# A change to a kernel

A Trainium2 kernel in raw Bass. Each change is traced through the code before it is run; then its result is given, and at the end why.

## The inputs

From the reference program:

~~~python
kernel_name = 'mk_gnn_ffn_d2_gnn_r32_b5c84f'
~~~

The reference program's inputs, by name, type and shape:

~~~text
x: float32 [10000, 512]
src: int32 [5000]
dst: int32 [5000]
edge_type_2: int32 [5000]
edge_weight1: float32 [5000, 1]
L0_gnn_basis1: float32 [30, 512, 512]
L0_gnn_att1: float32 [2, 30]
L0_gnn_gate_w1: float32 [2, 512, 1]
L0_gnn_root1: float32 [512, 512]
L0_gnn_bias1: float32 [512]
L0_gnn_basis2: float32 [30, 512, 512]
L0_gnn_att2: float32 [2, 30]
L0_gnn_gate_w2: float32 [2, 512, 1]
L0_gnn_root2: float32 [512, 512]
L0_gnn_bias2: float32 [512]
L0_ffn_gate_w: float32 [512, 16]
L0_ffn_w1: float32 [16, 512, 64]
L0_ffn_b1: float32 [16, 64]
L0_ffn_w2: float32 [16, 64, 512]
L0_ffn_b2: float32 [16, 512]
L0_ffn_sw1: float32 [512, 64]
L0_ffn_sb1: float32 [64]
L0_ffn_sw2: float32 [64, 512]
L0_ffn_sb2: float32 [512]
L1_gnn_eps: float32 [4]
L1_gnn_We: float32 [4, 1, 512]
L1_gnn_be: float32 [4, 512]
L1_gnn_W1: float32 [4, 512, 512]
L1_gnn_b1: float32 [4, 512]
L1_gnn_gamma: float32 [4, 512]
L1_gnn_beta: float32 [4, 512]
L1_gnn_W2: float32 [4, 512, 512]
L1_gnn_b2: float32 [4, 512]
L1_ffn_w_up: float32 [64, 512]
L1_ffn_w_down: float32 [512, 64]
~~~

## The kernel

This version passes the check below. Parts that the changes do not touch are left out, as marked.

~~~python
import concourse.bass as bass
from concourse import mybir
from concourse.alu_op_type import AluOpType as ALU
from contextlib import ExitStack, contextmanager
F32, F32R, BF16 = mybir.dt.float32, mybir.dt.float32r, mybir.dt.bfloat16
I32, U32 = mybir.dt.int32, mybir.dt.uint32
ACT = mybir.ActivationFunctionType
AX = mybir.AxisListType
P = 128
N, D, E = 10000, 512, 5000
KC = D // P
RELATIONS, BASES = 2, 30
EXPERTS, HID = 16, 64
CAP = 625
LAYERS = 4
GROUP = 256
TILES = GROUP // P
NG = -(-N // GROUP)
REST = N - (NG - 1) * GROUP
# ... lines 20 to 24 left out
def wait(eng, sem, value):
    if not isinstance(value, int) or value > 0:
        eng.wait_ge(sem, value)
def pipeline(eng, stages, count=NG, short_last=True, ways=2):
    deepest = max(lag for lag, _ in stages)
    first = deepest + ways
    turns = (count - int(short_last) - first) // ways
    def peeled(r):
        for lag, step in stages:
# ... lines 34 to 47 left out
        for lag, step in stages:
            if 0 <= r - lag < count:
                step(r - lag)
def wait_apart(eng, sem, value):
    wait(eng, sem, value)
    if not isinstance(value, int):
        eng.nop(nofuse=True)
def tiles_of(last):
    return [(0, REST)] if last else [(t, P) for t in range(TILES)]
def width_of(last):
    return REST if last else GROUP
def rows(dram, g, last):
    if last:
        return dram[g * GROUP:g * GROUP + REST, :].rearrange("(t p) d -> p t d", t=1)
    return dram[bass.ds(g * GROUP, GROUP), :].rearrange("(t p) d -> p t d", p=P)
def part(tile, last):
    return tile[0:REST, 0:1, :] if last else tile[:, :, :]
# ... lines 65 to 86 left out
            def sbuf(n, shape, dt=F32):
                return memory.enter_context(self.nc.sbuf_tensor(f"{name}_{n}", shape, dt))
            def psum(n, shape, dt=F32):
                return memory.enter_context(self.nc.psum_tensor(f"{name}_{n}", shape, dt))
# ... lines 91 to 102 left out
def row_stats(eng, s, g, x, bn, mv, last, negated=None):
# ... lines 104 to 121 left out
HI = 80
# ... lines 123 to 130 left out
EDGE_ROWS, LAST = 64 + ET, 64
# ... lines 132 to 140 left out
        def early_sbuf(n, shape, dt=F32):
# ... lines 142 to 153 left out
SIDE = 64
# ... lines 155 to 157 left out
def front_phase(core, ed, cst, src, dst, kind, weight, rows_in, normed, networks, combined):
    nc = core.nc
    W = 4
# ... lines 161 to 166 left out
    with core.phase("order", names) as (s, sbuf, psum):
# ... lines 168 to 179 left out
        place = [sbuf(f"place{q}", [HI, KEYS, P]) for q in range(W)]
# ... lines 181 to 187 left out
        shift = sbuf("shift", [ET, EDGE_ROWS])
# ... lines 189 to 200 left out
        ld, st = [s[f"ld{q}"] for q in range(W)], [s[f"st{q}"] for q in range(2)]
        HALF = SHARE // 2
# ... lines 203 to 219 left out
        last = lambda g: g == NG - 1
# ... lines 221 to 271 left out
                def load(g):
                    q = g % W
                    wait(eng, s["norm"], g - W + 1)
                    eng.dma_start(part(x[q], last(g)), rows(rows_in, g, last(g))).then_inc(ld[q], 16)
# ... lines 276 to 398 left out
                eng.tensor_scalar(final_i[:, :, :], end[:, :, :], -1.0, None, ALU.add).then_inc(s["place"], 1)
                eng.tensor_tensor(begin_i[:, :, :], end[:, :, :], cnt[:, :, :], ALU.subtract).then_inc(s["place"], 1)
                eng.tensor_scalar(any_[:, :, :], cnt[:, :, :], 0.0, None, ALU.is_gt).then_inc(s["place"], 1)
                eng.wait_ge(s["place"], 1)
                eng.tensor_scalar(to_i[:, :, :], final_i[:, :, :], 7, None, ALU.logical_shift_right).then_inc(s["place"], 1)
                eng.wait_ge(s["place"], 2)
                eng.tensor_scalar(from_i[:, :, :], begin_i[:, :, :], 7, None, ALU.logical_shift_right).then_inc(s["place"], 1)
                eng.wait_ge(s["place"], 5)
                eng.tensor_tensor(apart[:, :, :], to_i[:, :, :], from_i[:, :, :], ALU.not_equal).then_inc(s["place"], 1)
                eng.scalar_tensor_tensor(over[:, :, :], to_i[:, :, :], float(EP), final_i[:, :, :], ALU.add, ALU.subtract).then_inc(s["place"], 1)
                eng.wait_ge(s["place"], 7)
                eng.tensor_tensor(over[:, :, :], over[:, :, :], apart[:, :, :], ALU.mult).then_inc(s["place"], 1)
                eng.wait_ge(s["place"], 8)
                eng.tensor_tensor(over[:, :, :], over[:, :, :], final_i[:, :, :], ALU.add).then_inc(s["place"], 1)
                eng.wait_ge(s["place"], 9)
                eng.scalar_tensor_tensor(apart[:, :, :], over[:, :, :], float(ZERO_ROW), any_[:, :, :], ALU.subtract, ALU.mult).then_inc(s["place"], 1)
# ... lines 415 to 520 left out
        def early_sbuf(n, shape, dt=F32):
            return early.enter_context(nc.sbuf_tensor(f"cst_{n}", shape, dt))
        def sbuf(n, shape, dt=F32):
            return nc.alloc_sbuf_tensor(f"cst_{n}", shape, dt)
        self.half = sbuf("half", [P, KC])
        self.ident = sbuf("ident", [P, P])
        self.ident_b = sbuf("ident_b", [P, P], BF16)
        self.one = early_sbuf("one", [P, 1])
        self.iota = early_sbuf("iota", [P, P])
        self.index = early_sbuf("index", [P, 1])
        self.before = early_sbuf("before", [P, P])
        self.after = early_sbuf("after", [P, P])
        with core.phase("const", "a b") as (s, _, _), nc.Block() as block:
            @block.gpsimd
            def _(eng):
                eng.memset(self.half[:, :], -0.5)
                eng.iota(self.iota[:, :], [[1, P]], base=0, channel_multiplier=0, allow_small_or_imprecise_dtypes=True)
                eng.iota(self.index[:, :], [[1, 1]], base=0, channel_multiplier=1, allow_small_or_imprecise_dtypes=True).then_inc(s["a"], 1)
            @block.vector
            def _(eng):
                eng.wait_ge(s["a"], 1)
                for m, op in ((self.before, ALU.is_lt), (self.after, ALU.is_gt), (self.ident, ALU.is_equal),
                              (self.ident_b, ALU.is_equal)):
                    eng.tensor_scalar(m[:, :], self.iota[:, :], self.index[:, :], None, op)
                eng.memset(self.one[:, :], 1.0)
class Split:
    def __init__(self, s, raw, value, hi, lo):
        self.s, self.raw, self.value, self.hi, self.lo = s, raw, value, hi, lo
    def load(self, eng):
        eng.dma_start(self.raw[:, :, :], self.value).then_inc(self.s["w"], 16)
    def high(self, eng):
        eng.wait_ge(self.s["w"], 16)
        eng.activation(self.hi[:, :, :], self.raw[:, :, :], ACT.Copy).then_inc(self.s["whi"], 1)
    def low(self, eng):
        eng.wait_ge(self.s["whi"], 1)
        eng.tensor_tensor(self.lo[:, :, :], self.raw[:, :, :], self.hi[:, :, :].bitcast(F32), ALU.subtract).then_inc(self.s["wlo"], 1)
def chunked(w):
    return w.rearrange("(c p) n -> p c n", p=P)
def three(eng, out, a_hi, a_lo, b_hi, b_lo, start, stop):
    eng.matmul(out, a_hi, b_hi, start=start, stop=False)
    eng.matmul(out, a_lo, b_hi, start=False, stop=False)
    return eng.matmul(out, a_hi, b_lo, start=False, stop=stop)
def relation_phase(core, cst, ed, table, gate_w, combined, w_hi, w_lo, bias, root):
    nc = core.nc
    W = 4
    names = ("w whi wlo comb gw krow bias none mask ix swg0 swg1 swg2 swg3 z sig copy lo coef ch sel A pth ptl B res H hres "
             "zero bd st0 st1 st2 st3")
    with core.phase("relation", names) as (s, sbuf, psum):
# ... lines 569 to 573 left out
        xh = [sbuf(f"xh{q}", [P, D], F32R) for q in range(W)]
        xl = [sbuf(f"xl{q}", [P, D], F32R) for q in range(W)]
# ... lines 576 to 593 left out
        ga, st = [s[f"swg{q}"] for q in range(W)], [s[f"st{q}"] for q in range(W)]
        def run(eng, *stages):
            pipeline(eng, stages, count=ET, short_last=False, ways=W)
        with nc.Block() as block:
            @block.sync
            def _(eng):
# ... lines 600 to 613 left out
                def store(t):
                    eng.wait_ge(s["res"], t + 1)
                    eng.dma_start(ed.sums[0][t * P:(t + 1) * P, :], res[t % W][:, :]).then_inc(st[t % W], 16)
                    eng.dma_start(borders[t:t + 1, :], res[t % W][0:1, :]).then_inc(st[t % W], 16)
                    eng.dma_start(borders[LAST + t:LAST + t + 1, :], res[t % W][P - 1:P, :]).then_inc(st[t % W], 16)
# ... lines 619 to 631 left out
            def _(eng):
# ... lines 633 to 650 left out
                    eng.tensor_tensor(xl[q][:, :], x[q][:, :], xh[q][:, :].bitcast(F32), ALU.subtract).then_inc(s["lo"], 1)
# ... lines 652 to 666 left out
                def low(t, h, q, last):
                    eng.wait_ge(s["pth"], t + 1)
                    eng.tensor_tensor(ptl[q % 2][:, :, :, :], A[q % 2][:, :, :, :], pth[q % 2][:, :, :, :].bitcast(F32),
                                      ALU.subtract).then_inc(s["ptl"], 1)
# ... lines 671 to 684 left out
            def _(eng):
# ... lines 686 to 692 left out
                def high(t, h, q, last):
                    eng.wait_ge(s["A"], t + 1)
                    wait(eng, s["B"], t - 1)
                    eng.activation(pth[q % 2][:, :, :, :], A[q % 2][:, :, :, :], ACT.Copy).then_inc(s["pth"], 1)
# ... lines 697 to 721 left out
def root_phase(core, cst, ed, rows_in, root, half, rows_out, skip=None, normed=None, attr=None):
    nc = core.nc
    fin = skip is not None
    R, S = 4, 3
# ... lines 726 to 728 left out
    with core.phase("root", names) as (s, sbuf, psum):
        xin = [sbuf(f"xin{q}", [P, TILES, D]) for q in range(R)]
        agg = [sbuf(f"agg{q}", [P, TILES, D]) for q in range(R)]
        skp = [sbuf(f"skp{q}", [P, TILES, D]) for q in range(R)] if fin else None
        xh = [sbuf(f"xh{q}", [P, KC, GROUP], F32R) for q in range(2)]
        xl = [sbuf(f"xl{q}", [P, KC, GROUP], F32R) for q in range(2)]
# ... lines 735 to 738 left out
        T = [psum(f"T{q}", [P, KC, GROUP]) for q in range(2)]
        O = [psum(f"O{q}", [P, TILES, D]) for q in range(2)]
        ld, lx = [s[f"ld{q}"] for q in range(R)], [s[f"lx{q}"] for q in range(R)]
# ... lines 742 to 748 left out
        st, sn = [s[f"st{q}"] for q in range(S)], [s[f"sn{q}"] for q in range(S)]
        last = lambda g: g == NG - 1
        uses = lambda q: len(range(q, NG, S))
        with nc.Block() as block:
            @block.sync
            def _(eng):
                def load(g):
# ... lines 756 to 774 left out
            def _(eng):
                def turn_rows(g):
# ... lines 777 to 782 left out
                def product(g):
                    q = g % 2
                    eng.wait_ge(s["lo"], g + 1)
                    wait(eng, s["ya" if fin else "y"], g - 1)
                    for t, n in tiles_of(last(g)):
                        ts = slice(t * P, t * P + n)
                        for c in range(KC):
                            m = three(eng, O[q][0:n, t, :], xh[q][:, c, ts], xl[q][:, c, ts], root_hi[:, c, :], root_lo[:, c, :],
                                      c == 0, c == KC - 1)
                    m.then_inc(s["M"], 1)
                static_pipeline([(0, turn_rows), (1, product)], NG)
            @block.gpsimd
            def _(eng):
                def gather(g):
                    q = g % R
                    wait(eng, s["ya" if fin else "y"], g - R + 1)
                    for t, n in tiles_of(last(g)):
                        j = g * TILES + t
                        eng.indirect_dma_start(agg[q][0:n, t, :], None, ed.sums[0],
                                               bass.IndirectOffsetOnAxis(ap=ed.where[0][0:n, j:j + 1], axis=0)).then_inc(ga[q][t], 16)
                def rstd(g):
                    q = g % S
                    n, k = (REST, 1) if last(g) else (P, TILES)
# ... lines 806 to 809 left out
                static_pipeline([(0, gather)] + ([(R - 1, rstd)] if fin else []), NG)
            @block.scalar
            def _(eng):
                def high(g):
                    split_hi(eng, s, g, g % 2, last(g), T, xh)
                def finish(g):
                    q = g % S
                    eng.wait_ge(s["y"], g + 1)
                    if not fin:
                        eng.activation(part(y[q], last(g)), part(y[q], last(g)), ACT.Relu).then_inc(s["r"], 1)
                        eng.wait_ge(s["r"], g + 1)
                    eng.dma_start(rows(rows_out, g, last(g)), part(y[q], last(g))).then_inc(st[q], 16)
                def norm(g):
# ... lines 823 to 825 left out
                    for t, n in tiles_of(last(g)):
                        m = eng.activation(nrm[q][0:n, t, :], y[q][0:n, t, :], ACT.Identity, bias=nb[q][0:n, t:t + 1], scale=rs[q][0:n, t:t + 1])
                    m.then_inc(s["norm"], 1)
                    eng.wait_ge(s["norm"], g + 1)
                    eng.dma_start(rows(normed, g, last(g)), part(nrm[q], last(g))).then_inc(sn[q], 16)
                static_pipeline([(0, high), (2, finish)] + ([(3, norm)] if fin else []), NG)
# ... lines 832 to 836 left out
            def _(eng):
                def low(g):
                    split_lo(eng, s, g, g % 2, last(g), T, xh, xl)
                def total(g):
                    q, p, o = g % S, g % R, last(g)
                    eng.wait_ge(s["M"], g + 1)
                    for t, _ in tiles_of(o):
                        eng.wait_ge(ga[p][t], (g // R + 1) * 16)
                    wait(eng, st[q], g // S * 16)
                    if not fin:
                        eng.tensor_tensor(part(y[q], o), part(O[g % 2], o), part(agg[p], o), ALU.add).then_inc(s["y"], 1)
                        return
                    wait(eng, s["norm"], g - S + 1)
                    eng.tensor_tensor(part(y[q], o), part(O[g % 2], o), part(agg[p], o), ALU.add).then_inc(s["ya"], 1)
                    eng.wait_ge(lx[p], (g // R + 1) * 16)
                    eng.wait_ge(s["ya"], g + 1)
                    eng.tensor_tensor(part(y[q], o), part(y[q], o), part(skp[p], o), ALU.add).then_inc(s["y"], 1)
# ... lines 854 to 857 left out
                if attr:
                    eng.wait_ge(s["attr"], 32)
                    for j in range(2):
                        eng.tensor_copy(a_hi[j][:, :], a_in[j][:, :]).then_inc(s["at"], 1)
                    for j in range(2):
                        eng.wait_ge(s["at"], j + 1)
                        eng.tensor_tensor(a_lo[j][:, :], a_in[j][:, :], a_hi[j][:, :].bitcast(F32), ALU.subtract).then_inc(s["al"], 1)
                    eng.wait_ge(s["krow"], 16)
                static_pipeline([(0, low), (1, total)] + ([(0, selection)] if attr else []), NG)
def turn(eng, s, g, h, q, last, ready, x, T, ident):
    eng.wait_ge(ready[q], (h + 1) * 16)
    wait(eng, s["lo"], g - 1)
    for t, n in tiles_of(last):
        for c in range(KC):
            m = eng.transpose(T[q][:, c, t * P:t * P + n], x[q][0:n, t, c * P:(c + 1) * P], ident[0:n, 0:n])
    m.then_inc(s["T"], 1)
def split_hi(eng, s, g, q, last, T, xh):
    w = width_of(last)
    eng.wait_ge(s["T"], g + 1)
    wait(eng, s["M"], g - 1)
    eng.activation(xh[q][:, :, 0:w], T[q][:, :, 0:w], ACT.Copy).then_inc(s["hi"], 1)
def split_lo(eng, s, g, q, last, T, xh, xl):
    w = width_of(last)
    eng.wait_ge(s["hi"], g + 1)
    eng.tensor_tensor(xl[q][:, :, 0:w], T[q][:, :, 0:w], xh[q][:, :, 0:w].bitcast(F32), ALU.subtract).then_inc(s["lo"], 1)
SUB = P // EXPERTS
SUB_BITS = SUB.bit_length() - 1
LINE = N // SUB
TPE = 5
SL = CAP // TPE
ST = EXPERTS * TPE
# ... lines 889 to 1056 stand in the diff
    with core.phase("select", names) as (s, sbuf, psum):
        p = sbuf("p", [P, LINE])
        same = sbuf("same", [P, P])
        prior = sbuf("prior", [P, P])
        grp = sbuf("grp", [P, P])
        grp_i = sbuf("grp_i", [P, P], I32)
        own_i = sbuf("own_i", [P, 1], I32)
        own = sbuf("own", [P, 1])
        thr = [sbuf(f"thr{q}", [P, 1], I32) for q in range(2)]
        cand = [sbuf(f"cand{q}", [P, 1], I32) for q in range(2)]
        cnt = [sbuf(f"cnt{q}", [P, 1]) for q in range(2)]
        junk = [sbuf(f"junk{q}", [P, LINE]) for q in range(2)]
        gt = sbuf("gt", [P, LINE])
        eq = sbuf("eq", [P, LINE])
        scan = sbuf("scan", [P, LINE])
        need = sbuf("need", [P, 2])
        before = sbuf("before", [P, 1])
        last = sbuf("last", [P, LINE // BLOCK])
        two = sbuf("two", [P, 2])
        tot = [psum(f"tot{q}", [P, 1]) for q in range(2)]
        off = psum("off", [P, 2])
        sums = psum("sums", [P, 1])
        with nc.Block() as block:
            @block.sync
            def _(eng):
                eng.dma_start(p[:, :], probs.rearrange("e (k n) -> (e k) n", k=SUB)).then_inc(s["ld"], 16)
                lines = table.rearrange("(a b) w -> a b w", a=P)
# ... lines 1084 to 1090 left out
            def _(eng):
                eng.iota(grp_i[:, :], [[1, P]], base=0, channel_multiplier=0)
                eng.iota(own_i[:, :], [[1, 1]], base=0, channel_multiplier=1).then_inc(s["ibit"], 1)
# ... lines 1094 to 1106 left out
            def _(eng):
# ... lines 1108 to 1110 left out
                eng.memset(thr[0][:, :], 0).then_inc(s["one"], 1)
                eng.wait_ge(s["one"], 1)
                eng.tensor_copy(grp[:, :], grp_i[:, :])
                eng.tensor_copy(own[:, :], own_i[:, :]).then_inc(s["one"], 1)
                eng.wait_ge(s["one"], 2)
                eng.tensor_scalar(same[:, :], grp[:, :], own[:, :], None, ALU.is_equal).then_inc(s["one"], 1)
                eng.wait_ge(s["one"], 3)
                eng.tensor_tensor(prior[:, :], same[:, :], cst.after[:, :], ALU.mult).then_inc(s["blk"], 1)
                eng.wait_ge(s["ld"], 16)
# ... lines 1120 to 1142 left out
                eng.tensor_tensor(need[:, 1:2], need[:, 0:1], off[:, 0:1], ALU.subtract).then_inc(s["need"], 1)
# ... lines 1144 to 1158 left out
def slots_phase(core, table, ends, token, score):
    nc = core.nc
    W = 4
    names = "io r ends cmp blk row ix swr0 swr1 swr2 swr3 cnt put tok"
    with core.phase("slots", names) as (s, sbuf, psum):
# ... lines 1164 to 1179 left out
        def run(eng, *stages):
            pipeline(eng, stages, count=ST, short_last=False, ways=W)
        with nc.Block() as block:
            @block.sync
            def _(eng):
                eng.dma_start(end[:, :, :], ends.partition_broadcast(SL).rearrange("a (e b) -> a e b", e=EXPERTS)).then_inc(s["ends"], 16)
# ... lines 1186 to 1229 left out
def routed_phase(core, cst, rows_in, w1, b1, w2, b2, token, score, routed):
    nc = core.nc
    R = 2
    K = HID + 1
    HALF = SL * TPE // 2 + 2 - SL * TPE // 2 % 2
    names = ("w whi wlo ix T hi lo hm act gh gl one O ev "
             + " ".join(f"swg{i}" for i in range(TPE)) + " " + " ".join(f"sws{i}" for i in range(TPE)))
    with core.phase("routed", names) as (s, sbuf, psum):
        def ring(n, shape, dt=F32):
            return [sbuf(f"{n}{q}", shape, dt) for q in range(R)] * 2
        w1r, w1h, w1l = ring("w1r", [P, KC, HID]), ring("w1h", [P, KC, HID], F32R), ring("w1l", [P, KC, HID], F32R)
        w2r, w2h, w2l = ring("w2r", [K, D]), ring("w2h", [K, D], F32R), ring("w2l", [K, D], F32R)
        b1r = ring("b1r", [HID, 1])
# ... lines 1243 to 1245 left out
        xh, xl = ring("xh", [P, KC, 2 * HALF], F32R), ring("xl", [P, KC, 2 * HALF], F32R)
        act = sbuf("act", [K, 2, HALF])
        gh, gl = sbuf("gh", [K, 2, HALF], F32R), sbuf("gl", [K, 2, HALF], F32R)
        zero = sbuf("zero", [P, KC, 2 * HALF - SL * TPE])
        res = [sbuf(f"res{i}", [SL, D]) for i in range(TPE)]
        T = [psum(f"T{j}", [P, KC, P]) for j in range(3)]
        Hp = psum("Hp", [HID, 2, 512])
        O = [psum(f"O{j}", [SL, D]) for j in range(3)]
        ga, sc_ = [s[f"swg{i}"] for i in range(TPE)], [s[f"sws{i}"] for i in range(TPE)]
        gh_f, gl_f = (v.ap().rearrange("a b n -> a (b n)") for v in (gh, gl))
        def run(eng, *stages):
            pipeline(eng, stages, count=EXPERTS, short_last=False, ways=4)
        def tiles(*stages):
            return [(lag, step(i)) for i in range(TPE) for lag, step in stages]
        def used(i, n):
            return n - 1 if i < 2 else n - 2
        with nc.Block() as block:
            @block.sync
            def _(eng):
                def load(e, h, q, last):
# ... lines 1266 to 1292 left out
            def _(eng):
                def turn_slots(i):
                    def step(e, h, q, last):
# ... lines 1296 to 1302 left out
                def up(e, h, q, last):
# ... lines 1304 to 1312 left out
                def down(i):
                    def step(e, h, q, last):
# ... lines 1315 to 1323 left out
            def _(eng):
# ... lines 1325 to 1329 left out
                def high(e, h, q, last):
                    wait(eng, s["hm"], e - R + 1)
                    for i in range(TPE):
                        eng.wait_ge(s["T"], e * TPE + i + 1)
                        eng.activation(xh[q][:, :, i * SL:(i + 1) * SL], T[i % 3][:, :, 0:SL], ACT.Copy).then_inc(s["hi"], 1)
                def acts(e, h, q, last):
# ... lines 1336 to 1348 left out
            def _(eng):
                def index(e, h, q, last):
                    for i in range(TPE):
                        wait(eng, sc_[i], h * 16)
                    at = slice(e * TPE, e * TPE + TPE) if isinstance(e, int) else bass.ds(e * TPE, TPE)
# ... lines 1354 to 1357 left out
                    eng.tensor_tensor(w1l[q][:, :, :], w1r[q][:, :, :], w1h[q][:, :, :].bitcast(F32), ALU.subtract).then_inc(s["wlo"], 1)
                    eng.wait_ge(s["whi"], e * 2 + 2)
                    eng.tensor_tensor(w2l[q][:, :], w2r[q][:, :], w2h[q][:, :].bitcast(F32), ALU.subtract).then_inc(s["wlo"], 1)
                def low(i):
                    def step(e, h, q, last):
                        cols = slice(i * SL, (i + 1) * SL)
                        eng.wait_ge(s["hi"], e * TPE + i + 1)
                        eng.tensor_tensor(xl[q][:, :, cols], T[i % 3][:, :, 0:SL], xh[q][:, :, cols].bitcast(F32), ALU.subtract).then_inc(s["lo"], 1)
                    return step
                def weigh(i):
                    def step(e, h, q, last):
                        eng.wait_ge(s["ix"], e + 1)
                        wait(eng, sc_[i], e * 16)
                        eng.wait_ge(s["O"], e * TPE + i + 1)
                        eng.tensor_scalar(res[i][:, :], O[i % 3][:, :], sc[q][:, i:i + 1], None, ALU.mult).then_inc(s["ev"], 1)
                    return step
                def low_units(e, h, q, last):
                    eng.wait_ge(s["gh"], e + 1)
                    eng.tensor_tensor(gl[:, :, :], act[:, :, :], gh[:, :, :].bitcast(F32), ALU.subtract).then_inc(s["gl"], 1)
# ... lines 1377 to 1379 left out
def norm_phase(core, src, dst, half):
    nc = core.nc
    W = 4
    with core.phase("norm", "ld0 ld1 ld2 ld3 stats aggr var rstd norm st0 st1 st2 st3") as (s, sbuf, _):
# ... lines 1384 to 1387 left out
        ld, st = ([s[f"{n}{q}"] for q in range(W)] for n in ("ld", "st"))
        with nc.Block() as block:
            @block.sync
            def _(eng):
                def load(g, h, q, last):
                    wait_apart(eng, s["norm"], g - W + 1)
                    eng.dma_start(part(x[q], last), rows(src, g, last)).then_inc(ld[q], 16)
                pipeline(eng, [(0, load)], ways=W)
# ... lines 1396 to 1406 left out
            def _(eng):
                pipeline(eng, [(0, lambda g, h, q, last: row_rstd(eng, s, g, mv[q], half, rs[q], last))], ways=W)
            @block.scalar
            def _(eng):
                def store(g, h, q, last):
                    eng.wait_ge(s["norm"], g + 1)
                    eng.dma_start(rows(dst, g, last), part(y[q], last)).then_inc(st[q], 16)
# ... lines 1414 to 1420 left out
def message_phase(core, ed, table, layer, weight):
    nc = core.nc
    W, R = 4, 8
    CHUNK = 5
# ... lines 1425 to 1436 left out
        X = [psum(f"X{q}", [P, D]) for q in range(2)]
        B = [psum(f"B{q}", [P, D]) for q in range(2)]
        H = psum("H", [ET, D])
        ga, st = [s[f"swg{q}"] for q in range(R)], [s[f"st{q}"] for q in range(W)]
# ... lines 1441 to 1450 left out
                def store(t):
                    eng.wait_ge(s["res"], t + 1)
                    eng.dma_start(ed.sums[1][t * P:(t + 1) * P, :], res[t % W][:, :]).then_inc(st[t % W], 16)
                    eng.dma_start(borders[t:LAST + t + 1:LAST, :], res[t % W][0:P:P - 1, :]).then_inc(st[t % W], 16)
# ... lines 1455 to 1459 left out
            def _(eng):
                def gather(t):
                    wait(eng, s["z"], t - R + 1)
                    eng.indirect_dma_start(x[t % R][:, :], None, table,
                                           bass.IndirectOffsetOnAxis(ap=ed.partner[1][:, t:t + 1], axis=0)).then_inc(ga[t % R], 16)
                static_pipeline([(0, gather)], ET)
# ... lines 1466 to 1473 left out
                def low(t):
                    eng.wait_ge(s["mh"], t + 1)
                    wait(eng, s["B"], t - W + 1)
                    eng.scalar_tensor_tensor(ml[t % W][:, :], z[t % W][:, :], 0.0, mh[t % W][:, :].bitcast(F32),
                                             ALU.max, ALU.subtract).then_inc(s["ml"], 1)
# ... lines 1479 to 1485 left out
                def high(t):
                    eng.wait_ge(s["z"], t + 1)
                    wait(eng, s["B"], t - W + 1)
                    eng.activation(mh[t % W][:, :], z[t % W][:, :], ACT.Relu).then_inc(s["mh"], 1)
# ... lines 1490 to 1513 left out
def hidden_phase(core, cst, ed, table, eps, b1, w, layer, hT, stats):
    nc = core.nc
    wh, wl = w
    R = 3
    tiles = [(g, t, n) for g in range(NG) for t, n in tiles_of(g == NG - 1)]
# ... lines 1519 to 1522 left out
        xin = [sbuf(f"xin{q}", [P, TILES, D]) for q in range(2)]
        agg = [sbuf(f"agg{i}", [P, D]) for i in range(R)]
        xh = [sbuf(f"xh{q}", [P, KC, GROUP], F32R) for q in range(2)]
        xl = [sbuf(f"xl{q}", [P, KC, GROUP], F32R) for q in range(2)]
        T = [psum(f"T{q}", [P, KC, GROUP]) for q in range(2)]
        O = [psum(f"O{q}", [P, KC, GROUP]) for q in range(2)]
        ld, ga = (s["ld0"], s["ld1"]), [s[f"swg{i}"] for i in range(R)]
        last = lambda g: g == NG - 1
        at = lambda g: slice(g * GROUP, g * GROUP + width_of(last(g)))
# ... lines 1532 to 1538 left out
                def load(g):
                    wait(eng, s["T"], g - 1)
                    eng.dma_start(part(xin[g % 2], last(g)), rows(table, g, last(g))).then_inc(ld[g % 2], 16)
# ... lines 1542 to 1602 left out
        _, wh, wl = weight
# ... lines 1604 to 1616 left out
        O = [psum(f"O{q}", [P, TILES, D]) for q in range(2)]
        st = (s["st0"], s["st1"])
        at = lambda g, w_: slice(g * GROUP, g * GROUP + w_) if isinstance(g, int) else bass.ds(g * GROUP, w_)
# ... lines 1620 to 1627 left out
                def store(g, h, q, last):
                    wait_apart(eng, s["y"], g + 1)
                    eng.dma_start(rows(table, g, last), part(y[q], last)).then_inc(st[q], 16)
# ... lines 1631 to 1634 left out
            def _(eng):
                eng.wait_ge(s["var"], 1)
                eng.tensor_tensor(rs[:, :], mv[:, :, 1], cst.half[:, :], ALU.pow).then_inc(s["rstd"], 1)
# ... lines 1638 to 1652 left out
                def low(g, h, q, last):
                    w_ = width_of(last)
                    eng.wait_ge(s["hi"], g + 1)
                    eng.tensor_tensor(hl[q][:, :, 0:w_], hT[:, :, at(g, w_)], hh[q][:, :, 0:w_].bitcast(F32), ALU.subtract).then_inc(s["lo"], 1)
# ... lines 1657 to 1702 left out
        total = sbuf("total", [P, 2])
# ... lines 1704 to 1710 left out
            def _(eng):
                eng.dma_start(wu[:, :], w_up).then_inc(s["ld"], 16)
                eng.dma_start(wd[:, :, :], w_down.rearrange("(c p) h -> p c h", p=P)).then_inc(s["ld"], 16)
# ... lines 1714 to 1720 left out
                eng.tensor_reduce(total[:, 1:2], wd.ap().rearrange("a c h -> a (c h)"), AX.X, ALU.add, apply_absolute_value=True).then_inc(s["sum"], 1)
# ... lines 1722 to 1747 left out
def quantized_phase(core, cst, x2, gnn, up, down, scales, half, out):
    nc = core.nc
    LVL = 127.0
    W, R = 8, 4
# ... lines 1752 to 1754 left out
        def ring(n, shape, dt=F32):
            return [sbuf(f"{n}{q}", shape, dt) for q in range(R)] * (W // R)
# ... lines 1757 to 1765 left out
        T = psum("T", [P, KC, GROUP], BF16)
        U = psum("U", [P, TILES, HID])
        T2 = psum("T2", [HID, GROUP], BF16)
        O = psum("O", [P, TILES, D])
        ld, lg, st = ([s[f"{n}{q}"] for q in range(R)] * (W // R) for n in ("ld", "lg", "st"))
# ... lines 1771 to 1775 left out
                def load(g, h, q, last):
                    wait_apart(eng, s["y"], g - W + 1)
                    wait_apart(eng, s["x3"], g - R + 1)
                    eng.dma_start(part(x3[q], last), rows(x2, g, last)).then_inc(ld[q], 16)
                    eng.dma_start(part(gn[q], last), rows(gnn, g, last)).then_inc(lg[q], 16)
# ... lines 1781 to 1922 left out
                def store(g, h, q, last):
                    eng.wait_ge(s["y"], g + 1)
                    eng.dma_start(rows(out, g, last), part(yo[q], last)).then_inc(st[q], 16)
# ... lines 1926 to 1960 left out
def first_gnn(core, cst, ed, a, x, normed, hidden, rows_out, normed_out, combined):
    nc = core.nc
    for n, table in ((1, normed), (2, hidden)):
        with nc.sbuf_tensor(f"root_hi{n}", [P, KC, D], F32R) as hi, nc.sbuf_tensor(f"root_lo{n}", [P, KC, D], F32R) as lo:
            with nc.sbuf_tensor(f"w_hi{n}", [P, RELATIONS * KC, D], F32R) as w_hi, \
# ... lines 1966 to 2033 left out
~~~

## The check

Each version is built for the chip and then run in the instruction-level simulator with its race detector on. The run must end, and the outputs must be finite and agree with the reference within bounds. A version can fail by a data race, a semaphore race, a deadlock, NaN or inf, wrong values, a read of memory that it has not written, or a refusal by the build. The simulator fills memory that was never written with NaN and refuses most reads of bytes that still belong to an earlier tile. The race detector takes semaphore waits and drains, with what follows from them, as order. Queue order serves between TensorE's matmuls and transposes, except in the row-tile case below; on another engine it does not order a compute instruction's write after an earlier compute instruction's read, whatever the distance. It also counts as data races, when nothing orders them, two engines on one PSUM bank and 32-partition quadrant, reads included; two matmuls from different row tiles of one tiling mode into one bank and quadrant; and two Pool instructions in which different Q7 cores both read or both write the same 16 partitions, the cores being counted from each operand's start partition. A wait on an engine's compute instruction covers its earlier compute instructions. Most reads of SBUF or PSUM bytes last written under another tensor's name are refused, padding included.

## Change 1, to the kernel above

~~~diff
--- before.py
+++ after.py
@@ -889,168 +889,206 @@
 BLOCK = 125
 NB = N // BLOCK
 BITS = 30
+BATCHES = [range(b, min(b + 8, 32)) for b in range(0, 32, 8)] + [range(32, 36), range(36, NG)]
 def tokens_phase(core, cst, rows_in, residual, gate_w, w1, b1, w2, b2, probs, rows_out):
     nc = core.nc
     K = HID + 1
     M = HID + EXPERTS
     W = 4
+    MOST = max(len(b) for b in BATCHES)
     names = ("w whi wlo ld0 ld1 ld2 ld3 lr0 lr1 lr2 lr3 T hi lo hm act gh gl M y st0 st1 st2 st3 one "
              "LT L mx sub exp sum rec pr pt ptc st")
+    batch_of = {g: i for i, b in enumerate(BATCHES) for g in b}
+    done_at = [b[-1] for b in BATCHES]
     with core.phase("tokens", names) as (s, sbuf, psum):
-        def ring(n, shape, dt=F32):
-            return [sbuf(f"{n}{q}", shape, dt) for q in range(2)] * 2
-        xin, rsd, y = ([sbuf(f"{n}{q}", [P, TILES, D]) for q in range(W)] for n in ("xin", "rsd", "y"))
+        def ring(n, shape, dt=F32, ways=2):
+            return [sbuf(f"{n}{q}", shape, dt) for q in range(ways)]
+        xin, rsd, y = (ring(n, [P, TILES, D], ways=W) for n in ("xin", "rsd", "y"))
         xh, xl = ring("xh", [P, KC, GROUP], F32R), ring("xl", [P, KC, GROUP], F32R)
         w1r, w1h, w1l = (sbuf(n, [P, KC, M], dt) for n, dt in (("w1r", F32), ("w1h", F32R), ("w1l", F32R)))
         w2r, w2h, w2l = (sbuf(n, [K, D], dt) for n, dt in (("w2r", F32), ("w2h", F32R), ("w2l", F32R)))
         b1r = sbuf("b1r", [HID, 1])
         act, gh, gl = ring("act", [K, GROUP]), ring("gh", [K, GROUP], F32R), ring("gl", [K, GROUP], F32R)
         lt = ring("lt", [EXPERTS, GROUP])
-        mx, sm, rc = (ring(n, [P, TILES]) for n in ("mx", "sm", "rc"))
-        lg, ex, pr = (ring(n, [P, TILES, EXPERTS]) for n in ("lg", "ex", "pr"))
+        mx = ring("mx", [P, TILES])
+        sm, rc = (ring(n, [P, TILES * MOST]) for n in ("sm", "rc"))
+        lg, ex, pr = (ring(n, [P, TILES * MOST, EXPERTS]) for n in ("lg", "ex", "pr"))
         pT = sbuf("pT", [EXPERTS, NG * GROUP])
-        T = psum("T", [P, KC, GROUP])
-        Hp = [psum(f"Hp{q}", [M, 512]) for q in range(2)] * 2
-        O = psum("O", [P, TILES, D])
+        T = [psum(f"T{t}", [P, KC, P]) for t in range(TILES)]
+        Hp = [psum(f"Hp{q}", [M, 512]) for q in range(2)]
+        O = [psum(f"O{t}", [P, D]) for t in range(TILES)]
         L = psum("L", [P, TILES, EXPERTS])
         Q = psum("Q", [EXPERTS, GROUP])
         ld, lr, st = ([s[f"{n}{q}"] for q in range(W)] for n in ("ld", "lr", "st"))
+        last = lambda g: g == NG - 1
+        width = lambda g: width_of(last(g))
+        tiles = lambda g: tiles_of(last(g))
+        turned = lambda g: min((g + 1) * TILES, (NG - 1) * TILES + 1)
+        place = lambda g: slice((g - BATCHES[batch_of[g]][0]) * TILES, (g - BATCHES[batch_of[g]][0] + 1) * TILES)
+        def after(delay, step):
+            turns = {done_at[i] + delay + k: g for i, b in enumerate(BATCHES) for k, g in enumerate(b)}
+            return lambda r: step(turns[r]) if r in turns else None
+        def at_end(delay, step):
+            turns = {e + delay: i for i, e in enumerate(done_at)}
+            return lambda r: step(turns[r]) if r in turns else None
+        def lagged(lag, step):
+            return lambda r: step(r - lag) if 0 <= r - lag < NG else None
+        def run(*steps):
+            for r in range(NG + 8 + len(BATCHES[-1])):
+                for step in steps:
+                    step(r)
         with nc.Block() as block:
             @block.sync
             def _(eng):
+                def load(g):
+                    wait(eng, s["T"], turned(g - W) if g >= W else 0)
+                    eng.dma_start(part(xin[g % W], last(g)), rows(rows_in, g, last(g))).then_inc(ld[g % W], 16)
+                def load_residual(g):
+                    wait(eng, s["y"], turned(g - W) if g >= W else 0)
+                    eng.dma_start(part(rsd[g % W], last(g)), rows(residual, g, last(g))).then_inc(lr[g % W], 16)
+                def store(g):
+                    eng.wait_ge(s["y"], turned(g))
+                    eng.dma_start(rows(rows_out, g, last(g)), part(y[g % W], last(g))).then_inc(st[g % W], 16)
+                def store_probs(i):
+                    b = BATCHES[i]
+                    at = slice(b[0] * GROUP, min((b[-1] + 1) * GROUP, N))
+                    eng.wait_ge(s["ptc"], b[-1] + 1)
+                    eng.dma_start(probs[:, at], pT[:, at]).then_inc(s["st"], 16)
+                run(lagged(0, load), lagged(3, load_residual), lagged(8, store))
+                for i in range(len(BATCHES)):
+                    store_probs(i)
+                eng.wait_ge(s["st"], 16 * len(BATCHES))
+                for q in range(W):
+                    eng.wait_ge(st[q], 16 * (NG // W))
+            @block.tensor
+            def _(eng):
+                def turn_rows(g):
+                    eng.wait_ge(ld[g % W], (g // W + 1) * 16)
+                    for t, n in tiles(g):
+                        wait(eng, s["lo"], turned(g - 1) - TILES + 1 + t if g else 0)
+                        for c in range(KC):
+                            m = eng.transpose(T[t][:, c, 0:n], xin[g % W][0:n, t, c * P:(c + 1) * P], cst.ident[0:n, 0:n])
+                        m.then_inc(s["T"], 1)
+                def up(g):
+                    w_, q = width(g), g % 2
+                    if g == 0:
+                        eng.wait_ge(s["wlo"], 1)
+                    eng.wait_ge(s["lo"], turned(g))
+                    wait(eng, s["act"], g - 1)
+                    wait(eng, s["LT"], g - 1)
+                    for c in range(KC):
+                        m = three(eng, Hp[q][:, 0:w_], w1h[:, c, :], w1l[:, c, :], xh[q][:, c, 0:w_], xl[q][:, c, 0:w_], c == 0, c == KC - 1)
+                    m.then_inc(s["hm"], 1)
+                def down(g):
+                    q = g % 2
+                    eng.wait_ge(s["gl"], g + 1)
+                    for t, n in tiles(g):
+                        ts = slice(t * P, t * P + n)
+                        wait(eng, s["y"], turned(g - 1) - TILES + 1 + t if g else 0)
+                        three(eng, O[t][0:n, :], gh[q][:, ts], gl[q][:, ts], w2h[:, :], w2l[:, :], True, True).then_inc(s["M"], 1)
+                def turn_logits(g):
+                    eng.wait_ge(s["LT"], g + 1)
+                    wait(eng, s["sub"], g)
+                    for t, n in tiles(g):
+                        m = eng.transpose(L[0:n, t, :], lt[g % 2][:, t * P:t * P + n], cst.ident[0:EXPERTS, 0:EXPERTS])
+                    m.then_inc(s["L"], 1)
+                def turn_probs(g):
+                    i = batch_of[g]
+                    eng.wait_ge(s["pr"], i + 1)
+                    wait(eng, s["ptc"], g)
+                    for t, n in tiles(g):
+                        m = eng.transpose(Q[:, t * P:t * P + n], pr[i % 2][0:n, place(g).start + t, :], cst.ident[0:n, 0:n])
+                    m.then_inc(s["pt"], 1)
+                run(lagged(0, turn_rows), lagged(3, turn_logits), after(7, turn_probs), lagged(3, down), lagged(1, up))
+            @block.scalar
+            def _(eng):
+                def high(g):
+                    q = g % 2
+                    wait(eng, s["hm"], g - 1)
+                    for t, n in tiles(g):
+                        eng.wait_ge(s["T"], turned(g - 1) + t + 1 if g else t + 1)
+                        eng.activation(xh[q][:, :, t * P:t * P + n], T[t][:, :, 0:n], ACT.Copy).then_inc(s["hi"], 1)
+                    if g == 0:
+                        eng.wait_ge(s["w"], 80)
+                        eng.activation(w1h[:, :, :], w1r[:, :, :], ACT.Copy)
+                        eng.activation(w2h[:, :], w2r[:, :], ACT.Copy).then_inc(s["whi"], 1)
+                def acts(g):
+                    w_, q = width(g), g % 2
+                    if g == 0:
+                        eng.wait_ge(s["one"], 1)
+                    eng.wait_ge(s["hm"], g + 1)
+                    wait(eng, s["gl"], g - 1)
+                    eng.activation(act[q][0:HID, 0:w_], Hp[q][0:HID, 0:w_], ACT.Gelu_apprx_tanh, bias=b1r[:, :]).then_inc(s["act"], 1)
+                    eng.wait_ge(s["act"], g + 1)
+                    wait(eng, s["M"], turned(g - 2) if g >= 2 else 0)
+                    eng.activation(gh[q][:, 0:w_], act[q][:, 0:w_], ACT.Copy).then_inc(s["gh"], 1)
+                def copy_logits(g):
+                    w_ = width(g)
+                    eng.wait_ge(s["hm"], g + 1)
+                    wait(eng, s["L"], g - 1)
+                    eng.activation(lt[g % 2][:, 0:w_], Hp[g % 2][HID:M, 0:w_], ACT.Copy).then_inc(s["LT"], 1)
+                def exps(i):
+                    k = TILES * len(BATCHES[i])
+                    eng.wait_ge(s["sub"], done_at[i] + 1)
+                    wait(eng, s["pr"], i - 1)
+                    eng.activation(ex[i % 2][:, 0:k, :], lg[i % 2][:, 0:k, :], ACT.Exp).then_inc(s["exp"], 1)
+                def out(g):
+                    eng.wait_ge(s["pt"], g + 1)
+                    eng.activation(pT[:, g * GROUP:g * GROUP + width(g)], Q[:, 0:width(g)], ACT.Copy).then_inc(s["ptc"], 1)
                 eng.dma_start(w1r[:, :, 0:HID], chunked(w1)).then_inc(s["w"], 16)
                 eng.dma_start(w1r[:, :, HID:M], chunked(gate_w)).then_inc(s["w"], 16)
                 eng.dma_start(w2r[0:HID, :], w2).then_inc(s["w"], 16)
                 eng.dma_start(w2r[HID:K, :], b2.unsqueeze(0)).then_inc(s["w"], 16)
                 eng.dma_start(b1r[:, :], b1.unsqueeze(1)).then_inc(s["w"], 16)
-                def load(g, h, q, last):
-                    wait_apart(eng, s["T"], g - W + 1)
-                    eng.dma_start(part(xin[q], last), rows(rows_in, g, last)).then_inc(ld[q], 16)
-                def load_residual(g, h, q, last):
-                    wait_apart(eng, s["y"], g - W + 1)
-                    eng.dma_start(part(rsd[q], last), rows(residual, g, last)).then_inc(lr[q], 16)
-                pipeline(eng, [(0, load), (1, load_residual)], ways=W)
-                eng.wait_ge(s["ptc"], NG)
-                eng.dma_start(probs, pT[:, 0:N]).then_inc(s["st"], 16)
-                eng.wait_ge(s["st"], 16)
-            @block.tensor
-            def _(eng):
-                def turn_rows(g, h, q, last):
-                    eng.wait_ge(ld[q], (h + 1) * 16)
-                    wait(eng, s["lo"], g)
-                    for t, n in tiles_of(last):
-                        for c in range(KC):
-                            m = eng.transpose(T[:, c, t * P:t * P + n], xin[q][0:n, t, c * P:(c + 1) * P], cst.ident[0:n, 0:n])
-                    m.then_inc(s["T"], 1)
-                def up(g, h, q, last):
-                    w_ = width_of(last)
-                    eng.wait_ge(s["lo"], g + 1)
-                    wait(eng, s["act"], g - 1)
-                    wait(eng, s["LT"], g - 1)
-                    for c in range(KC):
-                        m = three(eng, Hp[q][:, 0:w_], w1h[:, c, :], w1l[:, c, :], xh[q][:, c, 0:w_], xl[q][:, c, 0:w_], c == 0, c == KC - 1)
-                    m.then_inc(s["hm"], 1)
-                def down(g, h, q, last):
-                    eng.wait_ge(s["gl"], g + 1)
-                    wait(eng, s["y"], g)
-                    for t, n in tiles_of(last):
+                run(lagged(0, high), lagged(2, copy_logits), lagged(2, acts), at_end(5, exps), after(7, out))
+            @block.vector
+            def _(eng):
+                def low(g):
+                    q = g % 2
+                    for t, n in tiles(g):
                         ts = slice(t * P, t * P + n)
-                        m = three(eng, O[0:n, t, :], gh[q][:, ts], gl[q][:, ts], w2h[:, :], w2l[:, :], True, True)
-                    m.then_inc(s["M"], 1)
-                def turn_logits(g, h, q, last):
-                    eng.wait_ge(s["LT"], g + 1)
-                    wait_apart(eng, s["sub"], g)
-                    for t, n in tiles_of(last):
-                        m = eng.transpose(L[0:n, t, :], lt[q][:, t * P:t * P + n], cst.ident[0:EXPERTS, 0:EXPERTS])
-                    m.then_inc(s["L"], 1)
-                def turn_probs(g, h, q, last):
-                    eng.wait_ge(s["pr"], g + 1)
-                    wait(eng, s["ptc"], g)
-                    for t, n in tiles_of(last):
-                        m = eng.transpose(Q[:, t * P:t * P + n], pr[q][0:n, t, :], cst.ident[0:n, 0:n])
-                    m.then_inc(s["pt"], 1)
-                eng.wait_ge(s["wlo"], 1)
-                pipeline(eng, [(0, turn_rows), (3, turn_logits), (6, turn_probs), (3, down), (1, up)], ways=W)
-            @block.scalar
-            def _(eng):
-                def high(g, h, q, last):
-                    w_ = width_of(last)
-                    eng.wait_ge(s["T"], g + 1)
-                    wait(eng, s["hm"], g - 1)
-                    eng.activation(xh[q][:, :, 0:w_], T[:, :, 0:w_], ACT.Copy).then_inc(s["hi"], 1)
-                def acts(g, h, q, last):
-                    w_ = width_of(last)
-                    eng.wait_ge(s["hm"], g + 1)
-                    wait(eng, s["gl"], g - 1)
-                    eng.activation(act[q][0:HID, 0:w_], Hp[q][0:HID, 0:w_], ACT.Gelu_apprx_tanh, bias=b1r[:, :]).then_inc(s["act"], 1)
-                    eng.wait_ge(s["act"], g + 1)
-                    wait(eng, s["M"], g - 1)
-                    eng.activation(gh[q][:, 0:w_], act[q][:, 0:w_], ACT.Copy).then_inc(s["gh"], 1)
-                def copy_logits(g, h, q, last):
-                    w = width_of(last)
-                    eng.wait_ge(s["hm"], g + 1)
-                    wait(eng, s["L"], g - 1)
-                    eng.activation(lt[q][:, 0:w], Hp[q][HID:M, 0:w], ACT.Copy).then_inc(s["LT"], 1)
-                def exps(g, h, q, last):
-                    n, k = (REST, 1) if last else (P, TILES)
-                    eng.wait_ge(s["sub"], g + 1)
-                    wait(eng, s["pr"], g - 1)
-                    eng.activation(ex[q][0:n, 0:k, :], lg[q][0:n, 0:k, :], ACT.Exp).then_inc(s["exp"], 1)
-                def out(g, h, q, last):
-                    wait_apart(eng, s["pt"], g + 1)
-                    w = width_of(last)
-                    at = slice(g * GROUP, g * GROUP + w) if isinstance(g, int) else bass.ds(g * GROUP, w)
-                    eng.activation(pT[:, at], Q[:, 0:w], ACT.Copy).then_inc(s["ptc"], 1)
-                def store(g, h, q, last):
-                    eng.wait_ge(s["y"], g + 1)
-                    eng.dma_start(rows(rows_out, g, last), part(y[q], last)).then_inc(st[q], 16)
-                eng.wait_ge(s["w"], 80)
-                eng.activation(w1h[:, :, :], w1r[:, :, :], ACT.Copy)
-                eng.activation(w2h[:, :], w2r[:, :], ACT.Copy).then_inc(s["whi"], 1)
-                eng.wait_ge(s["one"], 1)
-                pipeline(eng, [(0, high), (2, copy_logits), (2, acts), (4, exps), (6, out), (5, store)], ways=W)
-                for q in range(W):
-                    eng.wait_ge(st[q], 16 * (NG // W))
-            @block.vector
-            def _(eng):
-                def low(g, h, q, last):
-                    w_ = width_of(last)
-                    eng.wait_ge(s["hi"], g + 1)
-                    eng.tensor_tensor(xl[q][:, :, 0:w_], T[:, :, 0:w_], xh[q][:, :, 0:w_].bitcast(F32), ALU.subtract).then_inc(s["lo"], 1)
-                def low_units(g, h, q, last):
-                    w_ = width_of(last)
+                        eng.wait_ge(s["hi"], turned(g - 1) + t + 1 if g else t + 1)
+                        eng.tensor_tensor(xl[q][:, :, ts], T[t][:, :, 0:n], xh[q][:, :, ts].bitcast(F32), ALU.subtract).then_inc(s["lo"], 1)
+                    if g == 0:
+                        eng.wait_ge(s["whi"], 1)
+                        eng.tensor_tensor(w1l[:, :, :], w1r[:, :, :], w1h[:, :, :].bitcast(F32), ALU.subtract)
+                        eng.tensor_tensor(w2l[:, :], w2r[:, :], w2h[:, :].bitcast(F32), ALU.subtract).then_inc(s["wlo"], 1)
+                def low_units(g):
+                    w_, q = width(g), g % 2
                     eng.wait_ge(s["gh"], g + 1)
                     eng.tensor_tensor(gl[q][:, 0:w_], act[q][:, 0:w_], gh[q][:, 0:w_].bitcast(F32), ALU.subtract).then_inc(s["gl"], 1)
-                def total(g, h, q, last):
-                    eng.wait_ge(s["M"], g + 1)
-                    eng.wait_ge(lr[q], (h + 1) * 16)
-                    wait(eng, st[q], h * 16)
-                    eng.tensor_tensor(part(y[q], last), part(O, last), part(rsd[q], last), ALU.add).then_inc(s["y"], 1)
-                def shift(g, h, q, last):
-                    n, k = (REST, 1) if last else (P, TILES)
+                def total(g):
+                    q = g % W
+                    eng.wait_ge(lr[q], (g // W + 1) * 16)
+                    wait(eng, st[q], g // W * 16)
+                    for t, n in tiles(g):
+                        eng.wait_ge(s["M"], turned(g - 1) + t + 1 if g else t + 1)
+                        eng.tensor_tensor(y[q][0:n, t, :], O[t][0:n, :], rsd[q][0:n, t, :], ALU.add).then_inc(s["y"], 1)
+                def shift(g):
+                    n, k = (REST, 1) if last(g) else (P, TILES)
+                    i = batch_of[g]
+                    at = slice(place(g).start, place(g).start + k)
                     eng.wait_ge(s["L"], g + 1)
-                    eng.tensor_reduce(mx[q][0:n, 0:k], L[0:n, 0:k, :], AX.X, ALU.max).then_inc(s["mx"], 1)
+                    eng.tensor_reduce(mx[g % 2][0:n, 0:k], L[0:n, 0:k, :], AX.X, ALU.max).then_inc(s["mx"], 1)
                     eng.wait_ge(s["mx"], g + 1)
-                    wait(eng, s["exp"], g - 1)
-                    eng.tensor_tensor(lg[q][0:n, 0:k, :], L[0:n, 0:k, :], mx[q][0:n, 0:k].unsqueeze(2).to_broadcast([n, k, EXPERTS]),
+                    wait(eng, s["exp"], i - 1)
+                    eng.tensor_tensor(lg[i % 2][0:n, at, :], L[0:n, 0:k, :], mx[g % 2][0:n, 0:k].unsqueeze(2).to_broadcast([n, k, EXPERTS]),
                                       ALU.subtract).then_inc(s["sub"], 1)
-                def divide(g, h, q, last):
-                    n, k = (REST, 1) if last else (P, TILES)
-                    eng.wait_ge(s["exp"], g + 1)
-                    eng.tensor_reduce(sm[q][0:n, 0:k], ex[q][0:n, 0:k, :], AX.X, ALU.add).then_inc(s["sum"], 1)
-                    eng.wait_ge(s["sum"], g + 1)
-                    eng.reciprocal(rc[q][0:n, 0:k], sm[q][0:n, 0:k]).then_inc(s["rec"], 1)
-                    eng.wait_ge(s["rec"], g + 1)
-                    wait(eng, s["pt"], g - 1)
-                    eng.tensor_tensor(pr[q][0:n, 0:k, :], ex[q][0:n, 0:k, :], rc[q][0:n, 0:k].unsqueeze(2).to_broadcast([n, k, EXPERTS]),
+                def divide(i):
+                    k, q = TILES * len(BATCHES[i]), i % 2
+                    eng.wait_ge(s["exp"], i + 1)
+                    eng.tensor_reduce(sm[q][:, 0:k], ex[q][:, 0:k, :], AX.X, ALU.add).then_inc(s["sum"], 1)
+                    eng.wait_ge(s["sum"], i + 1)
+                    eng.reciprocal(rc[q][:, 0:k], sm[q][:, 0:k]).then_inc(s["rec"], 1)
+                    eng.wait_ge(s["rec"], i + 1)
+                    wait(eng, s["pt"], done_at[i - 2] + 1 if i >= 2 else 0)
+                    eng.tensor_tensor(pr[q][:, 0:k, :], ex[q][:, 0:k, :], rc[q][:, 0:k].unsqueeze(2).to_broadcast([P, k, EXPERTS]),
                                       ALU.mult).then_inc(s["pr"], 1)
                 for q in range(2):
+                    eng.memset(lg[q][:, :, :], 0.0)
                     m = eng.memset(act[q][HID:K, :], 1.0)
                 m.then_inc(s["one"], 1)
-                eng.wait_ge(s["whi"], 1)
-                eng.tensor_tensor(w1l[:, :, :], w1r[:, :, :], w1h[:, :, :].bitcast(F32), ALU.subtract)
-                eng.tensor_tensor(w2l[:, :], w2r[:, :], w2h[:, :].bitcast(F32), ALU.subtract).then_inc(s["wlo"], 1)
-                pipeline(eng, [(4, total), (4, shift), (0, low), (5, divide), (2, low_units)], ways=W)
+                run(lagged(4, total), lagged(4, shift), lagged(0, low), at_end(6, divide), lagged(2, low_units))
 def select_phase(core, cst, probs, table, ends):
     nc = core.nc
     names = "ld blk ibit cand cnt tot keep th gt eq sc tg off need okr pick count val rank st one"
~~~

### Trace

1. The diff in order.
 - `BATCHES` and `MOST`: groups 0 to 39 are split into batches, giving `batch_of` and `done_at`.
 - `ring` loses its `* 2`. `sm`, `rc`, `lg`, `ex`, `pr` grow to `TILES * MOST` columns. `T` and `O` become per-tile PSUM tensors.
 - New helpers: `turned`, `place`, `after`, `at_end`, `lagged`, `run`.
 - Sync: loads, residual loads, stores and per-batch `probs` stores.
 - Tensor: per-tile waits on `lo` and `y`; `turn_probs` moves to `after(7, ...)`.
 - Scalar: per-tile `high`, weight loads, `exps` per batch, `out` on `after(7, ...)`.
 - Vector: per-tile `low` and `total`, `shift` into batch slots, `divide` per batch, a memset of `lg`.

2. Constants. NG = ceil(10000/256) = 40 and REST = 10000 - 9984 = 16, so the last group has one tile of 16 rows. `BATCHES` is 0-7, 8-15, 16-23, 24-31, 32-35, 36-39, and `done_at` is [7, 15, 23, 31, 35, 39]. MOST = 8. `turned(g)` gives 2, 4, ..., 78, 79, which matches one increment per tile.

3. PSUM space. `T[t]` is [P, 4, 128] F32, 2048 bytes, one bank each; `Hp` takes two, `O[t]` is 512 F32 and takes two, `L` and `Q` one each. That is 8 of 8 banks. SBUF growth is a few KiB: `lg`, `ex`, `pr` go from 128 to 1024 bytes a slot, two slots each, about 5.3 KiB, plus 256 bytes less the old sizes for `sm` and `rc`. The phase's old total lies partly outside the diff's arithmetic concern, and nothing here suggests the limit is near.

4. Does the per-tile reuse of `T` hold? `turn_rows(g)` waits `s["lo"]` at `turned(g - 1) - TILES + 1 + t`. For g = 1 that is 1 for t = 0 and 2 for t = 1; for g = 39, t = 0 it is 77, the low of group 38's tile 0. `low` itself waits `hi`, so the ScalarE read of that bank has ended as well. The same form with `y` guards `O[t]` in `down`: g = 1 waits 1 and 2. ScalarE and VectorE never read `T[t]` together, since `low` waits the matching `hi` count.

5. Rings of two. `high(g)` waits `hm` at g - 1, so `up(g - 2)` has read `xh` and `xl`. `acts(g)` waits `gl` at g - 1 before writing `act`, and `M` at `turned(g - 2)` before writing `gh`; `low_units(g)` follows `gh`, so `gl` is covered. `up(g)` waits `act` and `LT` at g - 1, which frees `Hp[q]`. These close.

6. Is any lane of `lg` or `ex` read before it is written? `exps(i)` reads all 128 partitions over k = 2 * len(batch) columns, and group 39 writes only 16 partitions and one column. `eng.memset(lg[q][:, :, :], 0.0)` fills both slots on VectorE. The first `shift` write into `lg` follows `eng.wait_ge(s["mx"], g + 1)`, whose increment comes from a later VectorE instruction than the memsets, so the wait covers them. `exps` waits `sub` at `done_at[i] + 1`. Stale lanes are finite, either 0 or older logits.

7. Slot reuse over batches. `shift` of batch i waits `exp` at i - 1, so batch i - 2's read of `lg[i % 2]` has ended; `exps(i)` waits `pr` at i - 1 for `ex`; `divide(i)` waits `pt` at `done_at[i - 2] + 1` for `pr`. Each count is right provided every group's `pt` increment happens.

8. Does every group get a `turn_probs`? The schedule is `turns = {done_at[i] + delay + k: g for i, b in enumerate(BATCHES) for k, g in enumerate(b)}`, a dict keyed by turn. With delay 7:
 - batch 0: 14 to 21, groups 0 to 7;
 - batch 1: 22 to 29, groups 8 to 15;
 - batch 2: 30 to 37, groups 16 to 23;
 - batch 3: 31 + 7 + k = 38 to 45, groups 24 to 31;
 - batch 4: 35 + 7 + k = 42 to 45, groups 32 to 35;
 - batch 5: 46 to 49, groups 36 to 39.
 Keys 42 to 45 occur twice, and in a dict the later entry replaces the earlier. Groups 28, 29, 30 and 31 vanish. A batch of eight is followed by one that finishes only four turns later.

9. What does the loss do to the counts? `out` uses the same `after(7, out)`, so it loses the same four groups. After turn 41, `pt` has 28 increments and `ptc` has 28. At turn 42 the tensor queue runs `turn_logits(39)` and then `turn_probs(32)`. Its `eng.wait_ge(s["pr"], i + 1)` asks for 5, which `divide(4)` at turn 41 supplies (it waits `pt` at 24, already met). Next, `wait(eng, s["ptc"], g)` asks for 32. `ptc` stands at 28.

10. Can another instruction raise `ptc`? Only `out` increments it. ScalarE at turn 42 runs `out(32)`, which starts with `eng.wait_ge(s["pt"], g + 1)`, a wait for 33 while `pt` is 28. Only `turn_probs` raises `pt`, and it is held behind `ptc` at 32. TensorE and ScalarE hold each other. `down(39)`, queued behind `turn_probs(32)` in the same turn, is never reached, so VectorE's `total(39)` stops on `M`, and sync's `store(39)` stops on `y`.

11. Could an earlier stall or race come first? Sync's `load(8)` needs `T` at 10 from tensor turn 4; `load_residual(5)` needs `y` at 4 from vector turn 5; `store(0)` then frees `total(4)`. No cycle appears there. `exps`, `divide` and `turn_probs` sit at turns done+5, done+6 and done+7, so each producer precedes its consumer. Up to turn 41 the traced waits close.

12. Weighing. The operand forms, banks and reuse waits traced above close. The collision of keys 42 to 45 is fixed by the constants and holds on every schedule: four groups are never transposed, `ptc` stops at 28 against a wait for 32, and `pt` stops at 28 against 33. The forecast is a deadlock in the tokens phase, before any wrong `probs` value could be compared.

Verdict before the run: it deadlocks (chance of passing: 3 in 100).

### Result

The version deadlocked.

~~~text
DeadlockException: Deadlock detected!
simulate(): machine quiescent with 13 timeline(s) still parked — deadlock:
  The program has branches, so an instruction said to be still to come may never run.
  Core 0: PL is stuck at I-14884 (EventSemaphore): barrier_Pool_Activation_PE_DVE_SP_gather (Sem96) is 0 and must be >= 4. ACT I-14875 (Drain, just after kernel.py:1037) would add 1, but comes 12 instructions after I-14148, where ACT is stuck; 119 more instructions would add to it.
  Core 0: DVE is stuck at I-14858 (TensorTensor, kernel.py:1066): phase_sem18 (Sem118) is 78 and must be >= 79. PL I-24558 (TensorTensor, kernel.py:1827) would add 1, but comes 803 instructions after I-14884, where PL is stuck; 29 more instructions would add to it.
  Core 0: PE is stuck at I-13483 (Matmult, kernel.py:1000): phase_sem34 (Sem134) i
~~~

## Trying a fix

Step 8 found it: `after` overwrites keys 42 to 45. PE's stop at line 1000 on Sem134 fits step 9's `ptc` wait, though the message is cut there; DVE's 78 against 79 is `total(39)` on `M`. The repair below gives every group its own turn, in order.

~~~diff
--- before.py
+++ after.py
@@ -927,5 +927,9 @@
         place = lambda g: slice((g - BATCHES[batch_of[g]][0]) * TILES, (g - BATCHES[batch_of[g]][0] + 1) * TILES)
         def after(delay, step):
-            turns = {done_at[i] + delay + k: g for i, b in enumerate(BATCHES) for k, g in enumerate(b)}
+            turns, free = {}, 0
+            for e, b in zip(done_at, BATCHES):
+                free = max(free, e + delay)
+                turns.update(zip(range(free, free + len(b)), b))
+                free += len(b)
             return lambda r: step(turns[r]) if r in turns else None
         def at_end(delay, step):
@@ -935,5 +939,5 @@
             return lambda r: step(r - lag) if 0 <= r - lag < NG else None
         def run(*steps):
-            for r in range(NG + 8 + len(BATCHES[-1])):
+            for r in range(NG + 8 + MOST):
                 for step in steps:
                     step(r)
~~~

Groups 0 to 39 now take turns 14 to 53 one by one, and `run` covers turns 0 to 55, so `ptc` and `pt` can reach 40. The new risk is `divide(5)` at turn 45, which waits `pt` at 32 from `turn_probs(31)` in the same turn; that transpose needs only `pr` at 4 and `ptc` at 31, so no cycle forms. A fault hidden in the last batches or the `probs` stores remains possible. Chance of passing: 86 in 100.

The patched version passed the check.

The run confirms that each group now has a turn of its own and that the waits close; the patched version was not run on a chip. The patch cures the fault and keeps the batches. It gives up four turns at the tail: `turn_probs(39)` moves from turn 49 to 53. The longer `run` was not tested alone, but a bound of 52 would drop groups 38 and 39. `at_end` needs no mending: its keys are distinct.

## Why change 1 failed

The rule comes from the code: a dict keeps one value per key, and `after` keys its schedule by turn. Before the change, each step ran through `pipeline` at a fixed lag, which gives every group a turn of its own.

A chip should hang too: the Trainium skill's page on debugging hangs names unsatisfiable semaphore waits as a cause (not run).

The trace in hindsight. The forecast was right. Step 8 decided it by listing turn ranges per batch; steps 9 and 10 derived the blocked pair, and their counts hold when recounted from the code. Step 3 left the SBUF total unformed, since parts of it are not printed; the version reached the simulator, so the build accepted its space. Steps 4 to 7 on buffer reuse are borne out by the patched version, which keeps those waits and changes only the turns in `after` and the length of `run`.

To carry over. When a change schedules steps through a dict keyed by turn, list the turn range of every batch, and check that no two ranges overlap.
